# A change to a kernel

A Trainium2 kernel in Tile for eight cores. Each change is traced through the code before it is run; then its result is given, and at the end why.

## The inputs

From the reference program:

~~~python
kernel_name = 'mk_seq_preln_d1_jaxref_r8_15c86d'
~~~

The reference program's inputs, by name, type and shape, before any split over the cores:

~~~text
L0_attn_x: bfloat16 [32, 256, 128]
L0_attn_W_hg: bfloat16 [384, 128]
L0_attn_b_hg: bfloat16 [384]
L0_attn_W_out: bfloat16 [128, 192]
L0_attn_b_out: bfloat16 [128]
L0_attn_h0: bfloat16 [192]
L0_ffn_ln1_g: bfloat16 [128]
L0_ffn_ln1_b: bfloat16 [128]
L0_ffn_ln2_g: bfloat16 [128]
L0_ffn_ln2_b: bfloat16 [128]
L0_ffn_Wq: bfloat16 [128, 128]
L0_ffn_Wk: bfloat16 [128, 128]
L0_ffn_Wv: bfloat16 [128, 128]
L0_ffn_Wo: bfloat16 [128, 128]
L0_ffn_Wg: bfloat16 [128, 8]
L0_ffn_W1: bfloat16 [8, 128, 512]
L0_ffn_b1: bfloat16 [8, 512]
L0_ffn_W2: bfloat16 [8, 512, 128]
L0_ffn_b2: bfloat16 [8, 128]
~~~

## The kernel

This version passes the check below.

~~~python
import math
from concourse import mybir
F32 = mybir.dt.float32
F16 = mybir.dt.float16
BF = mybir.dt.bfloat16
U16 = mybir.dt.uint16
I32 = mybir.dt.int32
ACT = mybir.ActivationFunctionType
ALU = mybir.AluOpType
AX = mybir.AxisListType
EPS = 1e-5
NS = 4
YW = 258
DEN_MAX, DEN_MIN = 5e33, 1e-25
SC = 1.0 / math.sqrt(8.0)
def input_shard_spec():
    ax = ("core_a", "core_b", "hbm")
    return {"L0_attn_x": (ax, None, None), "L0_ffn_W1": (ax, None, None), "L0_ffn_b1": (ax, None)}
LAT = {"PE": 0.18, "ACT": 0.18, "DVE": 0.12, "POOL": 0.15}
SAME = 0.06
TARDY = 0.04
PRI = {"zero": 17.5, "check": 38.4, "ones": 16.9, "pool": -4.2, "gru": -6.9, "wout": 22.9, "h0": -2.8, "vec": 0.3,
       "w1": -1.8, "gather": -3.2, "front": [-1.7, 3.9, 6.3, 9.1], "scores": [7.9, 7.4, 9.3, 8.8], "exps":
       [-8.1, -15.8, -10.5, 8.7], "pvs": [8.3, 9.8, 9.7, 7.5], "post": [6.1, 7.3, 2.6, 4.4], "moe1": [7.8,
       5.7, 6.5, 3.2], "gelu": [0.1, 0.7, 22.4, -17.7], "moe2": [5.4, 4.9, 6.6, -3.3], "combine": [4.0, 8.6,
       25.8, 37.8], "residual": [11.3, 39.7, 19.9, 31.9]}
class Plan:
    def __init__(self, slots):
        self.free = dict.fromkeys(LAT, 0.4)
        self.slots = {k: [(0.0, None)] * n for k, n in slots.items()}
        self.ev = {}
        self.live = []
    def add(self, prio, gen):
        self.live.append([prio, gen, (0.0, None), next(gen)])
    def seen(self, when, eng):
        t, src = when
        return t + (LAT[src] if src != eng else SAME) if src else t
    def ready(self, item):
        _, _, clock, r = item
        deps = [] if r.dep is not None else [clock]
        for d in r.dep or ():
            if d not in self.ev:
                return None
            deps.append(self.ev[d])
        for a in r.acq:
            if not self.slots[a]:
                return None
            deps.append(min(self.slots[a]))
        best = None
        for e, dur in r.on:
            st = max([self.free[e]] + [self.seen(d, e) for d in deps])
            if best is None or st + dur < best[1]:
                best = (st, st + dur, e, dur)
        return best
    def run(self):
        while self.live:
            pick = None
            for item in self.live:
                b = self.ready(item)
                if b is not None and (pick is None or b[0] + TARDY * item[0] < pick[0]):
                    pick = (b[0] + TARDY * item[0], item, b)
            _, item, (st, end, e, dur) = pick
            r = item[3]
            for a in r.acq:
                self.slots[a].remove(min(self.slots[a]))
            self.free[e] = end
            for a in r.rel:
                self.slots[a].append((end, e))
            for k in r.ev:
                self.ev[k] = (end, e)
            item[2] = (end, e)
            try:
                item[3] = item[1].send(e)
            except StopIteration:
                self.live.remove(item)
class R:
    def __init__(self, on, dur=None, dep=None, ev=(), acq=(), rel=()):
        self.on = [(on, dur)] if isinstance(on, str) else on
        self.dep, self.ev = dep, ev
        self.acq, self.rel = acq, rel
def kernel(tc, ins, outs):
    nc = tc.nc
    ins = {k: v[:] for k, v in ins.items()}
    x = ins["L0_attn_x"]
    out = outs[0][:]
    V, S, G, T = nc.vector, nc.scalar, nc.gpsimd, nc.tensor
    with (
        tc.sbuf_pool(name="cst", bufs=1) as cst,
        tc.sbuf_pool(name="wk", bufs=4) as wk,
        tc.sbuf_pool(name="pp", bufs=4) as pp,
        tc.sbuf_pool(name="pr", bufs=12) as pr,
        tc.psum_pool(name="big", bufs=3) as big,
        tc.psum_pool(name="pa", bufs=2) as pa,
    ):
        xs = [cst.tile([128, 2, 128], BF, name=f"x{s}") for s in range(NS)]
        whg = cst.tile([96, 4, 128], BF, name="whg")
        bhg = cst.tile([96, 4], BF, name="bhg")
        h0 = cst.tile([96, 2], BF, name="h0")
        wout = cst.tile([128, 192], BF, name="wout")
        vecs = cst.tile([128, 4], BF, name="vecs")
        wq4 = cst.tile([128, 4, 128], BF, name="wq4")
        wg = cst.tile([128, 8], BF, name="wg")
        w1 = cst.tile([128, 512], BF, name="w1")
        b1 = cst.tile([1, 512], BF, name="b1")
        b2 = cst.tile([8, 128], BF, name="b2")
        w2 = cst.tile([128, 8, 4, 128], BF, name="w2")
        woT = cst.tile([97, 2, 128], BF, name="woT")
        nc.sync.dma_start(out=xs[0][:], in_=x[0].rearrange("(p j) d -> p j d", j=2))
        nc.scalar.dma_start(out=whg[:], in_=ins["L0_attn_W_hg"].rearrange("(c p) d -> p c d", p=96))
        S.preload_act_table(ACT.Exp)
        with nc.allow_non_contiguous_dma("tiny vectors"):
            nc.sync.dma_start(out=bhg[:], in_=ins["L0_attn_b_hg"].rearrange("(c p) -> p c", p=96))
            nc.sync.dma_start(out=xs[1][:], in_=x[1].rearrange("(p j) d -> p j d", j=2))
            nc.sync.dma_start(out=h0[:], in_=ins["L0_attn_h0"].rearrange("(c p) -> p c", p=96))
            nc.sync.dma_start(out=wout[:], in_=ins["L0_attn_W_out"])
            nc.sync.dma_start(out=woT[96:97, 1, :], in_=ins["L0_attn_b_out"].unsqueeze(0))
            for s in range(2, NS):
                nc.sync.dma_start(out=xs[s][:], in_=x[s].rearrange("(p j) d -> p j d", j=2))
            for i, n in enumerate(["L0_ffn_ln1_g", "L0_ffn_ln1_b", "L0_ffn_ln2_g", "L0_ffn_ln2_b"]):
                nc.sync.dma_start(out=vecs[:, i : i + 1], in_=ins[n].unsqueeze(1))
        for i, n in enumerate("qkvo"):
            nc.sync.dma_start(out=wq4[:, i, :], in_=ins["L0_ffn_W" + n])
        nc.sync.dma_start(out=w1[:], in_=ins["L0_ffn_W1"][0])
        nc.sync.dma_start(out=b1[:], in_=ins["L0_ffn_b1"])
        nc.sync.dma_start(out=wg[:], in_=ins["L0_ffn_Wg"])
        nc.sync.dma_start(out=b2[:], in_=ins["L0_ffn_b2"])
        nc.sync.dma_start(out=w2[:], in_=ins["L0_ffn_W2"].rearrange("e (p c) d -> p e c d", c=4))
        nhalf = cst.tile([128, 2], F32, name="nhalf")
        mq = cst.tile([96, 1], F32, name="mq")
        idf = cst.tile([128, 128], F32, name="idf")
        ident = cst.tile([128, 128], F16, name="ident")
        identb = cst.tile([128, 128], BF, name="identb")
        n1 = [cst.tile([128, 2, 128], F16, name=f"n1_{i}") for i in range(NS)]
        n2 = [cst.tile([128, 2, 128], F32, name=f"n2_{i}") for i in range(NS)]
        vaug = [cst.tile([128, 2, 16, 9], F16, name=f"vaug{i}") for i in range(NS)]
        hs = [cst.tile([97, 2, 256], F16, name=f"hs{i}") for i in range(NS)]
        qk = [cst.tile([128, 2, 256], F16, name=f"qk{i}") for i in range(NS)]
        kz = [cst.tile([128, 4, 256], F16, name=f"kz{i}") for i in range(2)] * 2
        qm = [cst.tile([128, 4, 256], F16, name=f"qm{i}") for i in range(NS)]
        x1s = [cst.tile([128, 2, 128], F32, name=f"x1_{i}") for i in range(NS)]
        x2s = [cst.tile([128, 2, 128], F32, name=f"x2_{i}") for i in range(NS)]
        mTs = [cst.tile([128, 2, 128], F16, name=f"mT{i}") for i in range(NS)]
        wts = [cst.tile([128, 2, 8], F32, name=f"wts{i}") for i in range(NS)]
        acs = [cst.tile([128, 2, 128], F32, name=f"ac{i}") for i in range(NS)]
        vecf = cst.tile([128, 4], F32, name="vecf")
        hm = cst.tile([128, 4], F32, name="hm")
        iota8 = cst.tile([128, 2, 8], F32, name="iota8")
        e127 = cst.tile([1, 128], F16, name="e127")
        um = cst.tile([128, 128], F32, name="um")
        A = cst.tile([128, 128], F16, name="A")
        A32 = cst.tile([128, 128], F32, name="A32")
        wg32 = cst.tile([128, 8], F32, name="wg32")
        w1m = cst.tile([128, 4, 128], F16, name="w1m")
        w1f = cst.tile([128, 8, 4, 128], F16, name="w1f")
        wgh = cst.tile([128, 2, 8], F16, name="wgh")
        whc = cst.tile([96, 4, 128], F16, name="whc")
        whT = cst.tile([128, 4, 96], F16, name="whT")
        h0s = cst.tile([96, 2], F32, name="h0s")
        th0 = cst.tile([96, 2], F32, name="th0")
        yo = cst.tile([128, NS, YW], BF, name="yo")
        every = cst.tile([128, NS, 8, YW], BF, name="every")
        recs = cst.tile([128, NS, 2, 16], F32, name="recs")
        ones = cst.tile([128, 1], F32, name="ones")
        rlim = cst.tile([128, 2], F32, name="rlim")
        safe = cst.tile([128, 1], F32, name="safe")
        bad = cst.tile([1, 1], I32, name="bad")
        def cp(eng, o, i):
            if eng == "ACT":
                S.copy(o, i)
            elif eng == "POOL":
                G.tensor_copy(o, i)
            else:
                V.tensor_copy(o, i)
        plan = Plan({"pa": 2, "big": 3, "pp": 12, "h1": 4})
        loaded = {("x", 0): 2.4, "whg": 3.3, ("x", 1): 4.3, "h0": 4.4, "wout": 4.9, ("x", 2): 5.6, ("x", 3): 6.0,
                  "vecs": 8.0, ("w", 0): 8.4, ("w", 1): 8.8, ("w", 2): 9.1, ("w", 3): 9.5, "w1": 9.8, "b1": 10.2,
                  "wg": 10.5, "b2": 10.8, "w2": 14.5}
        loaded.update({(k, -1, 7): 0.0 for k in ("sc", "p", "pc", "h", "g", "y")})
        loaded[("sc", -2, 7)] = 0.0
        plan.ev.update({k: (t, None) for k, t in loaded.items()})
        def VG(eng):
            return V if eng == "DVE" else G
        def prep_pool():
            yield R("POOL", 0.03, ev=["nhalf"])
            G.memset(nhalf[:], -0.5)
            yield R("POOL", 0.03, ev=["mq"])
            G.memset(mq[:], -0.25)
            yield R("POOL", 0.15)
            G.memset(idf[:], 0.0)
            yield R("POOL", 0.03, ev=[("n1one", 0)])
            G.memset(n1[0][:, :, 127:128], 1.0)
            yield R("POOL", 0.5, ev=["idf"])
            G.affine_select(out=idf[:], in_=idf[:], compare_op=ALU.not_equal, fill=1.0, base=0,
                            pattern=[[-1, 128]], channel_multiplier=1)
            yield R("POOL", 0.23, ev=["ident"])
            G.tensor_copy(ident[:], idf[:])
            yield R("POOL", 0.23, ev=["identb"])
            G.tensor_copy(identb[:], idf[:])
            for i in range(1, NS):
                yield R("POOL", 0.03, ev=[("n1one", i)])
                G.memset(n1[i][:, :, 127:128], 1.0)
        def prep_ones():
            for i in range(NS):
                yield R("POOL", 0.24, ev=[("hsone", i)])
                G.memset(hs[i][96:97, 1, :], 1.0)
                yield R("POOL", 0.15, ev=[("vone", i)])
                G.memset(vaug[i][:, :, :, 8:9], 1.0)
                yield R("POOL", 0.03, ev=[("n2one", i)])
                G.memset(n2[i][:, :, 127:128], 1.0)
        def prep_zero():
            for i in range(2):
                e = yield R([("DVE", 0.55), ("POOL", 0.9)], ev=[("kz0", i), ("kz0", i + 2)])
                VG(e).memset(kz[i][:], 0.0)
        def prep_gru():
            for c in (2, 3, 0, 1):
                yield R("DVE", 0.16, dep=["whg"])
                V.tensor_scalar(whc[:, c, 0:127], whg[:, c, 0:127], whg[:, c, 127:128], 2.0 if c < 2 else 1.0,
                                ALU.subtract, ALU.mult)
            yield R("DVE", 0.14, ev=["whc"])
            V.tensor_copy(whc[:, 2:4, 127], bhg[:, 2:4])
            V.tensor_scalar(whc[:, 0:2, 127], bhg[:, 0:2], 2.0, 1.0, ALU.mult, ALU.add)
            yield R("PE", 0.32, dep=["whc", "ident"], acq=["pa"])
            pt = pa.tile([128, 4, 96], F16, name="pt", tag="pa")
            for c in range(4):
                T.transpose(pt[:, c, :], whc[:, c, :], ident[0:96, 0:96])
            yield R("ACT", 0.37, ev=["whT"], rel=["pa"])
            S.copy(whT[:], pt[:])
        def prep_out():
            yield R("PE", 0.21, dep=["wout", "identb"], acq=["pa"])
            pt2 = pa.tile([96, 2, 128], BF, name="pt2", tag="pa")
            for c in range(2):
                T.transpose(pt2[:, c, :], wout[:, 96 * c : 96 * c + 96], identb[:])
            yield R("ACT", 0.26, ev=["woT"], rel=["pa"])
            S.mul(woT[0:96], pt2[:], 0.25)
        def prep_h0():
            yield R("ACT", 0.1, dep=["h0"])
            S.activation(th0[:], h0[:], ACT.Tanh, scale=0.5)
            yield R("DVE", 0.2, ev=["h0s"])
            V.scalar_tensor_tensor(h0s[:], h0[:], 2.0, th0[:], ALU.mult, ALU.max)
            V.tensor_scalar(h0s[:], h0s[:], 1.0, 2.0, ALU.add, ALU.mult)
        def prep_vec():
            yield R("DVE", 0.2, dep=["idf"], ev=["hm"])
            V.reduce_sum(hm[:], idf[:].rearrange("p (r j d) -> p j r d", r=4, j=4), axis=AX.XY)
            yield R("DVE", 0.07, dep=["vecs"], ev=["vecf"])
            V.tensor_copy(vecf[:], vecs[:])
        def prep_moe():
            yield R("POOL", 0.15, dep=["w1", "idf", "vecf"], ev=["iota"])
            G.iota(iota8[:], pattern=[[0, 2], [1, 8]], base=0, channel_multiplier=0, allow_small_or_imprecise_dtypes=True)
            yield R("POOL", 0.25)
            G.memset(e127[:], 0.0)
            G.memset(e127[:, 127:128], 1.0)
            yield R("POOL", 0.3)
            G.affine_select(out=um[:], in_=idf[:], compare_op=ALU.not_equal, fill=-1.0, base=-127,
                            pattern=[[0, 128]], channel_multiplier=1)
            yield R("DVE", 0.27)
            V.tensor_scalar(A32[:], um[:], vecf[:, 2:3], None, ALU.mult)
            V.tensor_copy(A32[:, 127:128], vecf[:, 3:4])
            yield R("POOL", 0.23, ev=["A"])
            G.tensor_copy(A[:], A32[:])
            yield R("PE", 0.97, dep=["A", "b1"], acq=["big"])
            pw = big.tile([128, 512], F32, name="pw", tag="big")
            T.matmul(pw[:], lhsT=A[:], rhs=w1[:], start=True, stop=False)
            T.matmul(pw[:], lhsT=e127[:], rhs=b1[:], start=False, stop=True)
            e = yield R([("ACT", 0.48), ("DVE", 0.6)], rel=["big"], ev=["w1m"])
            cp(e, w1m[:].rearrange("d c p -> d p c"), pw[:].rearrange("d (p c) -> d p c", c=4))
        def prep_moe2():
            yield R("POOL", 1.0, dep=["w1m"], ev=["w1f"])
            with tc.collective(replica_groups=[list(range(8))], shared_outs=[w1f[:]], sems=1) as cc:
                (recv,) = cc.sems
                inc = cc.remote_dma_broadcast_einops(w1f[:], w1m[:], remote_sem=recv, repeat="R p c f -> S p R c f")
                cc.wait_inc(recv, inc, acquire=[w1f[:]])
            yield R("POOL", 0.13, dep=["w1f", "wg"])
            G.tensor_copy(wg32[:], wg[:])
            yield R("PE", 0.43, acq=["pa"])
            pw = pa.tile([128, 8], F32, name="pwg", tag="pa")
            T.matmul(pw[:], lhsT=A32[:], rhs=wg32[:], start=True, stop=True)
            yield R("DVE", 0.2, rel=["pa"], ev=["wgf"])
            V.tensor_copy(wgh[:, 0, :], pw[:])
            V.tensor_tensor(wgh[:, 1, :], pw[:], wgh[:, 0, :], ALU.subtract)
        def stats(src, name):
            st = wk.tile([128, 2, 6], F32, name=f"st{name}")
            mv = wk.tile([128, 2, 2], F32, name=f"mv{name}")
            for j in range(2):
                V.bn_stats(st[:, j, :], src[:, j, :])
            for j in range(2):
                V.bn_aggr(mv[:, j, :], st[:, j, :])
            return mv
        def ev2(act, dve):
            return [("ACT", act), ("DVE", dve)]
        def affine(eng, dst, src, a, b):
            if eng == "ACT":
                S.activation(dst, src, ACT.Copy, scale=a, bias=b)
            else:
                VG(eng).tensor_scalar(dst, src, a, b, ALU.mult, ALU.add)
        def normalise(eng, dst, src, mv, r, w=128):
            if eng == "DVE":
                for j in range(2):
                    V.tensor_scalar(dst[:, j, 0:w], src[:, j, 0:w], mv[:, j, 0:1], r[:, j : j + 1], ALU.subtract, ALU.mult)
            else:
                nmu = wk.tile([128, 2], F32, name="nmu", bufs=8)
                G.tensor_scalar(nmu[:], mv[:, :, 0], -1.0, 0.0, ALU.mult, ALU.add)
                for j in range(2):
                    G.tensor_scalar(dst[:, j, 0:w], src[:, j, 0:w], nmu[:, j : j + 1], r[:, j : j + 1], ALU.add, ALU.mult)
        def front(s):
            warm = 1.0 if s < 2 else 0.65
            yield R("DVE", 0.65, dep=[("x", s), "nhalf"])
            mv = stats(xs[s], "a")
            rs = wk.tile([128, 2], F32, name="rsa")
            V.tensor_scalar(rs[:], mv[:, :, 1], EPS, None, ALU.add)
            yield R("POOL", 0.66)
            G.tensor_tensor(rs[:], rs[:], nhalf[:], ALU.pow)
            e = yield R([("DVE", 0.45), ("POOL", 1.15)], ev=[("n1", s)])
            normalise(e, n1[s], xs[s], mv, rs, 127)
            yield R("PE", 0.21 * warm, acq=["pa"], dep=[("n1", s), ("n1one", s), "ident"])
            pn = pa.tile([128, 2, 128], F16, name="pn", tag="pa")
            for j in range(2):
                T.transpose(pn[:, j, :], n1[s][:, j, :], ident[:])
            e = yield R(ev2(0.26, 0.33), rel=["pa"], ev=[("nT", s)])
            nT = wk.tile([128, 128, 2], F16, name="nT")
            cp(e, nT[:].rearrange("d p j -> d j p"), pn[:])
            nTf = nT[:].rearrange("d p j -> d (p j)")
            if s == 0:
                yield R("PE", 0.43 * warm, dep=[("nT", s), "whT"], acq=["big"], ev=[("hgg", s)])
                hgg = big.tile([96, 2, 256], F32, name="hgg", tag="big")[:]
            else:
                yield R("PE", 0.86 * warm, dep=[("nT", s), "whT"], acq=["big"], ev=[("hgg", s), ("hgh", s)])
                hg = big.tile([96, 4, 256], F32, name="hg", tag="big")
                hgg, hgh = hg[:, 0:2, :], hg[:, 2:4, :]
            for c in range(2):
                T.matmul(hgg[:, c, :], lhsT=whT[:, 2 + c, :], rhs=nTf, start=True, stop=True)
            if s == 0:
                yield R("PE", 0.43 * warm, dep=[("hgg", s)], acq=["big"], ev=[("hgh", s)])
                hgh = big.tile([96, 2, 256], F32, name="hgh", tag="big")[:]
            for c in range(2):
                T.matmul(hgh[:, c, :], lhsT=whT[:, c, :], rhs=nTf, start=True, stop=True)
            yield R("ACT", 0.48, dep=[("hgg", s)], ev=[("tg", s)], rel=["big"] if s == 0 else [])
            tg = wk.tile([96, 2, 256], F16, name="tg")
            S.activation(tg[:], hgg, ACT.Tanh, scale=0.5)
            yield R("ACT", 0.57, ev=[("th", s)], dep=[("hgh", s), "mq"])
            th = wk.tile([96, 2, 256], F16, name="th")
            S.activation(th[:], hgh, ACT.Tanh, scale=0.25, bias=mq[:])
            e = yield R([("DVE", 0.2), ("POOL", 0.59), ("ACT", 0.52)], dep=[("tg", s)], ev=[("z2", s)])
            z2 = wk.tile([96, 2, 256], F16, name="z2")
            affine(e, z2[:], tg[:], 1.0, 1.0)
            e = yield R([("DVE", 0.2), ("POOL", 0.59), ("ACT", 0.52)], dep=[("tg", s)], ev=[("ca", s)])
            ca = wk.tile([96, 2, 256], F16, name="ca")
            affine(e, ca[:], tg[:], -0.5, 0.5)
            yield R("DVE", 0.6, dep=[("th", s)], rel=["big"], ev=[("u", s)])
            u = wk.tile([96, 2, 256], F16, name="u")
            V.scalar_tensor_tensor(u[:], th[:], 1.0, hgh, ALU.add, ALU.max)
            e = yield R([("DVE", 0.34), ("POOL", 1.12)], dep=[("u", s), ("z2", s)], ev=[("cb", s)])
            cb = wk.tile([96, 2, 256], F16, name="cb")
            VG(e).tensor_mul(cb[:], u[:], z2[:])
            for c in range(2):
                yield R("DVE", 0.65, dep=["h0s", ("hsone", s), ("cb", s), ("ca", s)], ev=[("hs", s, c)])
                V.tensor_tensor_scan(hs[s][0:96, c, :], ca[:, c, :], cb[:, c, :], h0s[:, c : c + 1], ALU.mult, ALU.add)
            yield R("PE", 0.43 * warm, acq=["pa"], dep=["woT", ("hs", s, 1)])
            py = pa.tile([128, 2, 128], F32, name="py", tag="pa")
            for j in range(2):
                T.matmul(py[:, j, :], lhsT=hs[s][0:96, 0, j::2], rhs=woT[0:96, 0, :], start=True, stop=False)
                T.matmul(py[:, j, :], lhsT=hs[s][:, 1, j::2], rhs=woT[:, 1, :], start=False, stop=True)
            yield R("DVE", 0.34, rel=["pa"])
            x1 = x1s[s]
            V.tensor_add(x1[:], py[:], xs[s][:])
            yield R("DVE", 0.65)
            mv = stats(x1, "b")
            r2 = wk.tile([128, 2], F32, name="r2")
            V.tensor_scalar(r2[:], mv[:, :, 1], 1.0 + EPS, EPS * EPS, ALU.mult, ALU.add)
            yield R("POOL", 0.66)
            G.tensor_tensor(r2[:], r2[:], nhalf[:], ALU.pow)
            mvs[s] = mv
            plan.add(PRI["residual"][s], residual(s))
            e = yield R([("DVE", 0.51), ("POOL", 1.15)])
            nh = wk.tile([128, 2, 128], F16, name="nh")
            normalise(e, nh, x1, mv, r2)
            yield R("PE", 0.21 * warm, acq=["pa"], ev=[("ph", s)])
            ph = pa.tile([128, 2, 128], F16, name="ph", tag="pa")
            for j in range(2):
                T.transpose(ph[:, j, :], nh[:, j, :], ident[:])
            e = yield R([("DVE", 0.32), ("ACT", 0.47)], rel=["pa"], ev=[("hT", s)], dep=[("ph", s), "vecf"])
            hT = wk.tile([128, 2, 128], F16, name="hT")
            if e == "ACT":
                S.activation(hT[:], ph[:], ACT.Identity, scale=vecf[:, 0:1], bias=vecf[:, 1:2])
            else:
                V.tensor_scalar(hT[:], ph[:], vecf[:, 0:1], vecf[:, 1:2], ALU.mult, ALU.add)
            hTf = hT[:].rearrange("d j p -> d (j p)")
            yield R("PE", 0.64 * warm, acq=["big"], dep=[("hT", s), ("w", 0), ("w", 1), ("w", 2)], ev=[("pq", s)])
            pq = big.tile([128, 4, 256], F32, name="pq", tag="big")
            T.matmul(pq[:, 0, :], lhsT=wq4[:, 0, :], rhs=hTf, start=True, stop=True)
            T.matmul(pq[:, 1, :], lhsT=wq4[:, 1, :], rhs=hTf, start=True, stop=True)
            for j in range(2):
                T.matmul(pq[:, 2, 128 * j : 128 * j + 128], lhsT=hT[:, j, :], rhs=wq4[:, 2, :], start=True, stop=True)
            e = yield R(ev2(0.48, 0.6), ev=[("qk", s)])
            cp(e, qk[s][:], pq[:, 0:2, :])
            for j in range(4):
                e = yield R([("DVE", 0.2), ("POOL", 0.45)], dep=[("qk", s), "hm"], ev=[("qm", s, j)])
                if e == "DVE":
                    V.tensor_scalar(qm[s][:, j, :], qk[s][:, 0, :], hm[:, j : j + 1], None, ALU.mult)
                else:
                    G.tensor_scalar(qm[s][:, j, :], qk[s][:, 0, :], hm[:, j : j + 1], 1.0, ALU.mult, ALU.mult)
                for r in {0: (0, 1), 2: (2, 3)}.get(j, ()):
                    e = yield R([("DVE", 0.13), ("POOL", 0.33)], dep=[("qk", s), ("kz0", s), ("sc", s - 2, 7)], ev=[("kz", s, r)])
                    cp(e, kz[s][32 * r : 32 * r + 32, r, :], qk[s][32 * r : 32 * r + 32, 1, :])
                if j == 0:
                    e = yield R(ev2(0.26, 0.33), rel=["big"], ev=[("vaug", s)], dep=[("vone", s), ("qk", s)])
                    cp(e, vaug[s][:, :, :, 0:8], pq[:, 2, :].rearrange("p (j h d) -> p j h d", j=2, d=8))
        mvs = {}
        def residual(s):
            mv = mvs[s]
            yield R("POOL", 0.16, dep=[("ph", s)])
            r1 = wk.tile([128, 2], F32, name="r1")
            G.tensor_scalar(r1[:], mv[:, :, 1], 1.0, EPS, ALU.mult, ALU.add)
            yield R("POOL", 0.66)
            G.tensor_tensor(r1[:], r1[:], nhalf[:], ALU.pow)
            yield R("POOL", 1.15, ev=[("x2", s, 0), ("x2", s, 1)])
            normalise("POOL", x2s[s], x1s[s], mv, r1)
        pcs, scs, ps = {}, {}, {}
        def heads(hp):
            return [(hp % 4) + 8 * (hp // 4), (hp % 4) + 8 * (hp // 4) + 4]
        def scores(s):
            for hp in range(8):
                yield R("PE", 0.53 if s or hp > 2 else 0.86, acq=["big"],
                        dep=[("qm", s, hp % 4), ("kz", s, 2 * (hp // 4) + 1), ("sc", s, hp - 1) if hp else ("sc", s - 1, 7)],
                        ev=[("sc", s, hp)])
                sc = scs[s, hp] = big.tile([128, 2, 2, 256], F32, name="sc", tag="big")
                for i, h in enumerate(heads(hp)):
                    for kt in range(2):
                        T.matmul(sc[:, i, kt, :], lhsT=kz[s][:, h // 4, 128 * kt : 128 * kt + 128], rhs=qm[s][:, h % 4, :],
                                 start=True, stop=True)
        def exps(s):
            for hp in range(8):
                yield R("ACT", 0.904, acq=["pp"], rel=["big"], dep=[("sc", s, hp), ("p", s, hp - 1) if hp else ("p", s - 1, 7)], ev=[("p", s, hp)])
                p = ps[s, hp] = pr.tile([128, 2, 2, 256], BF, name="p")
                S.activation(p[:], scs[s, hp][:], ACT.Exp, scale=SC)
        def pvs(s):
            for hp in range(8):
                yield R("PE", 0.24, acq=["pa"] if hp == 0 else [], rel=["pp"], dep=[("p", s, hp), ("vaug", s), ("pc", s - 1, 7)], ev=[("pc", s, hp)])
                if hp == 0:
                    pcs[s] = pa.tile([128, 2, 16, 9], F32, name="pc", tag="pa")
                p = ps[s, hp]
                for i, h in enumerate(heads(hp)):
                    for qt in range(2):
                        for kt in range(2):
                            T.matmul(pcs[s][:, qt, h, :], lhsT=p[:, i, kt, 128 * qt : 128 * qt + 128],
                                     rhs=vaug[s][:, kt, h, :], start=(kt == 0), stop=(kt == 1))
        def post(s):
            yield R("DVE", 0.1, dep=[("pc", s, 7)], ev=[("rec", s)])
            pc = pcs[s]
            rec = recs[:, s]
            V.reciprocal(rec, pc[:, :, :, 8])
            yield R("DVE", 0.36, rel=["pa"])
            cx = wk.tile([128, 2, 16, 8], F16, name="cx")
            V.tensor_tensor(cx[:], pc[:, :, :, 0:8], rec.unsqueeze(3).to_broadcast([128, 2, 16, 8]), ALU.mult)
            yield R("PE", 0.21 * 0.65, acq=["pa"])
            pcT = pa.tile([128, 2, 128], F16, name="pcT", tag="pa")
            for j in range(2):
                T.transpose(pcT[:, j, :], cx[:, j].rearrange("p h d -> p (h d)"), ident[:])
            yield R("DVE", 0.33, rel=["pa"])
            cT = wk.tile([128, 2, 128], F16, name="cT")
            V.tensor_copy(cT[:], pcT[:])
            yield R("PE", 0.21 * 0.65, acq=["pa"], ev=[("po", s)])
            po = pa.tile([128, 2, 128], F32, name="po", tag="pa")
            for j in range(2):
                T.matmul(po[:, j, :], lhsT=cT[:, j, :], rhs=wq4[:, 3, :], start=True, stop=True)
            yield R("DVE", 0.34, rel=["pa"], dep=[("po", s), ("x2", s, 1)])
            x3 = wk.tile([128, 2, 128], F32, name="x3")
            V.tensor_add(x3[:], po[:], x2s[s][:])
            yield R("DVE", 0.65)
            mv = stats(x3, "c")
            rs = wk.tile([128, 2], F32, name="rsc")
            V.tensor_scalar(rs[:], mv[:, :, 1], EPS, None, ALU.add)
            yield R("POOL", 0.66, ev=[("rsc", s)])
            G.tensor_tensor(rs[:], rs[:], nhalf[:], ALU.pow)
            e = yield R([("DVE", 0.51), ("POOL", 1.15)], dep=[("rsc", s), ("n2one", s)], ev=[("n2", s)])
            normalise(e, n2[s], x3, mv, rs, 127)
            yield R("POOL", 0.68, dep=[("rsc", s)], ev=[("ac", s)])
            G.tensor_tensor(acs[s][:], x3[:], x1s[s][:], ALU.add)
            yield R("PE", 0.45 * 0.65, acq=["pa"], dep=[("n2", s)])
            pm = pa.tile([128, 2, 128], F32, name="pm", tag="pa")
            for j in range(2):
                T.transpose(pm[:, j, :], n2[s][:, j, :], idf[:])
            e = yield R(ev2(0.26, 0.33), ev=[("mT", s)])
            cp(e, mTs[s][:], pm[:])
            yield R("DVE", 0.34, rel=["pa"], ev=[("mlo", s)])
            mlo = wk.tile([128, 2, 128], F16, name="mlo")
            V.tensor_tensor(mlo[:], pm[:], mTs[s][:], ALU.subtract)
            yield R("PE", 0.4, acq=["pa"], dep=[("mlo", s), ("mT", s), "wgf"])
            pl = pa.tile([128, 2, 8], F32, name="pl", tag="pa")
            for j in range(2):
                T.matmul(pl[:, j, :], lhsT=mTs[s][:, j, :], rhs=wgh[:, 0, :], start=True, stop=False)
                T.matmul(pl[:, j, :], lhsT=mTs[s][:, j, :], rhs=wgh[:, 1, :], start=False, stop=False)
                T.matmul(pl[:, j, :], lhsT=mlo[:, j, :], rhs=wgh[:, 0, :], start=False, stop=True)
            yield R("DVE", 0.07, rel=["pa"])
            lg = wk.tile([128, 2, 8], F32, name="lg")
            V.tensor_copy(lg[:], pl[:])
            yield R("DVE", 0.45, ev=[("dl", s)])
            mx = wk.tile([128, 2, 8], F32, name="mx")
            ix = wk.tile([128, 2, 8], U16, name="ix")
            for j in range(2):
                V.max(mx[:, j, :], lg[:, j, :])
            dl = wk.tile([128, 2], F32, name="dl")
            V.tensor_sub(dl[:], mx[:, :, 0], mx[:, :, 1])
            for j in range(2):
                V.max_index(ix[:, j, :], mx[:, j, :], lg[:, j, :])
            yield R("ACT", 0.1, ev=[("tw", s)])
            tw = wk.tile([128, 2], F32, name="tw")
            S.activation(tw[:], dl[:], ACT.Tanh, scale=0.5)
            yield R("DVE", 0.22, dep=[("dl", s), "iota"])
            ixf = wk.tile([128, 2, 2], F32, name="ixf")
            V.tensor_copy(ixf[:], ix[:, :, 0:2])
            m1 = wk.tile([128, 2, 8], F32, name="m1")
            m2 = wk.tile([128, 2, 8], F32, name="m2")
            V.tensor_tensor(m1[:], iota8[:], ixf[:, :, 0:1].to_broadcast([128, 2, 8]), ALU.is_equal)
            V.tensor_tensor(m2[:], iota8[:], ixf[:, :, 1:2].to_broadcast([128, 2, 8]), ALU.is_equal)
            yield R("DVE", 0.45, dep=[("tw", s)])
            w12 = wk.tile([128, 2, 2], F32, name="w12")
            V.tensor_scalar(w12[:, :, 0], tw[:], 0.5, 0.5, ALU.mult, ALU.add)
            V.tensor_scalar(w12[:, :, 1], tw[:], -0.5, 0.5, ALU.mult, ALU.add)
            V.tensor_mul(m1[:], m1[:], w12[:, :, 0:1].to_broadcast([128, 2, 8]))
            V.tensor_mul(m2[:], m2[:], w12[:, :, 1:2].to_broadcast([128, 2, 8]))
            V.tensor_add(wts[s][:], m1[:], m2[:])
            wh = wk.tile([128, 2, 8], F16, name="wh")
            V.tensor_copy(wh[:], wts[s][:])
            yield R("PE", 0.2 * 0.65, acq=["pa"])
            pwt = pa.tile([8, 2, 128], F16, name="pwt", tag="pa")
            for j in range(2):
                T.transpose(pwt[:, j, :], wh[:, j, :], ident[:])
            yield R("DVE", 0.33, rel=["pa"], ev=[("wT", s)])
            wT = wk.tile([8, 2, 128], F16, name="wT")
            V.tensor_copy(wT[:], pwt[:])
            yield R("PE", 0.21 * 0.65, acq=["pa"], dep=[("wT", s), "b2"], ev=[("pb", s)])
            pb = pa.tile([128, 2, 128], F32, name="pb", tag="pa")
            for j in range(2):
                T.matmul(pb[:, j, :], lhsT=wT[:, j, :], rhs=b2[:], start=True, stop=True)
            yield R("DVE", 0.34, rel=["pa"], ev=[("acb", s)], dep=[("pb", s), ("ac", s)])
            V.tensor_add(acs[s][:], pb[:], acs[s][:])
        phs, h1s, ys = {}, {}, {}
        def moe1(s):
            for e in range(8):
                yield R("PE", 0.54, acq=["big"], dep=[("mT", s), "w1f", ("sc", NS - 1, 7), ("h", s - 1, 7)], ev=[("h", s, e)])
                ph1 = phs[s, e] = big.tile([128, 4, 256], F32, name="ph1", tag="big")
                for c in range(4):
                    T.matmul(ph1[:, c, :], lhsT=w1f[:, e, c, :], rhs=mTs[s][:].rearrange("d j p -> d (j p)"),
                             start=True, stop=True)
        def gelu(s):
            if s == 0:
                yield R("ACT", 1.3, dep=[("p", NS - 1, 7)], ev=["table"])
                S.preload_act_table(ACT.Gelu_apprx_tanh)
            for e in range(8):
                yield R("ACT", 0.904, acq=["h1"], rel=["big"], dep=[("h", s, e), ("g", s - 1, 7), "table"], ev=[("g", s, e)])
                h1 = h1s[s, e] = pp.tile([128, 4, 256], F16, name="h1")
                S.activation(h1[:], phs[s, e][:], ACT.Gelu_apprx_tanh)
        def moe2(s):
            for e in range(8):
                yield R("PE", 0.56, acq=["pa"], rel=["h1"], dep=[("g", s, e), "w2", ("pb", s), ("y", s - 1, 7)], ev=[("y", s, e)])
                h1 = h1s[s, e]
                y2 = ys[s, e] = pa.tile([128, 2, 128], F32, name="y2", tag="pa")
                for j in range(2):
                    for c in range(4):
                        T.matmul(y2[:, j, :], lhsT=h1[:, c, 128 * j : 128 * j + 128], rhs=w2[:, e, c, :],
                                 start=(c == 0), stop=(c == 3))
        def combine(s):
            for e in range(8):
                ac, y2 = acs[s], None
                yield R("DVE", 0.52, rel=["pa"], dep=[("y", s, e), ("acb", s)], ev=[("o", s, e)])
                y2 = ys[s, e]
                for j in range(2):
                    dst = yo[:, s, 128 * j : 128 * j + 128] if e == 7 else ac[:, j, :]
                    V.scalar_tensor_tensor(dst, y2[:, j, :], wts[s][:, j, e : e + 1], ac[:, j, :], ALU.mult, ALU.add)
            yield R("POOL", 1.0, dep=[("o", s, 7), "safe"], ev=[("sent", s)])
            send(s)
        def send(s):
            w = YW if s == 0 else 256
            parts = [slice(0, 64), slice(64, 128)] if s == NS - 1 else [slice(0, 128)]
            dst = out.rearrange("(r s) (p j) d -> s p r (j d)", s=NS, j=2)[s]
            with tc.collective(replica_groups=[list(range(8))], shared_outs=[every[:, s, :, 0:w]], sems=len(parts)) as cc:
                incs = [cc.remote_dma_broadcast_einops(every[h, s, :, 0:w], yo[h, s, 0:w], remote_sem=sem,
                                                       repeat="R p f -> S p R f") for h, sem in zip(parts, cc.sems)]
                for h, sem, inc in zip(parts, cc.sems, incs):
                    cc.wait_inc(sem, inc, acquire=[every[h, s, :, 0:w]])
            for h in parts:
                nc.sync.dma_start(out=dst[h], in_=every[h, s, :, 0:256])
        def check():
            yield R("POOL", 0.1, ev=["ones"])
            G.memset(ones[:], 1.0)
            G.memset(yo[:, 0, 257:258], 0.0)
            yield R("DVE", 0.8, dep=[("rec", i) for i in range(NS)], ev=["safe"])
            rf = recs[:].rearrange("p s j h -> p (s j h)")
            V.tensor_reduce(rlim[:, 0:1], rf, axis=AX.X, op=ALU.min)
            V.tensor_reduce(rlim[:, 1:2], rf, axis=AX.X, op=ALU.max)
            V.tensor_scalar(safe[:], rlim[:, 0:1], 1.0 / DEN_MAX, None, ALU.is_ge)
            V.scalar_tensor_tensor(yo[:, 0, 256:257], rlim[:, 1:2], 1.0 / DEN_MIN, safe[:], ALU.is_le, ALU.mult)
            yield R("DVE", 0.1, dep=[("sent", 0), ("o", 1, 5)])
            V.tensor_reduce(safe[:], every[:, 0, :, 256], axis=AX.X, op=ALU.min)
            yield R("PE", 0.1, dep=["ones", ("y", 2, 0)], acq=["pa"])
            pk = pa.tile([1, 1], F32, name="pk", tag="pa")
            T.matmul(pk[:], lhsT=safe[:], rhs=ones[:], start=True, stop=True)
            yield R("DVE", 0.1, rel=["pa"])
            V.tensor_scalar(bad[:], pk[:], 127.5, None, ALU.is_lt)
        def advance(gen):
            try:
                next(gen)
            except StopIteration:
                pass
        def guarded(s):
            pc = pcs[s] = pa.tile([128, 2, 16, 9], F32, name="pcg", tag="pa")
            for h in range(16):
                r, j = h // 4, h % 4
                for qt in range(2):
                    sq = big.tile([128, 256], F32, name="sq", tag="big")
                    T.matmul(sq[:], lhsT=qm[s][32 * r : 32 * r + 32, j, 128 * qt : 128 * qt + 128],
                             rhs=qk[s][32 * r : 32 * r + 32, 1, :], start=True, stop=True)
                    nm = wk.tile([128, 1], F32, name="nm")
                    V.reduce_max(nm[:], sq[:], axis=AX.X)
                    V.tensor_scalar(nm[:], nm[:], -SC, None, ALU.mult)
                    pq = wk.tile([128, 256], BF, name="pqg")
                    S.activation(pq[:], sq[:], ACT.Exp, scale=SC, bias=nm[:])
                    pt = big.tile([128, 2, 128], BF, name="ptg", tag="big")
                    for kt in range(2):
                        T.transpose(pt[:, kt, :], pq[:, 128 * kt : 128 * kt + 128], identb[:])
                    pk = wk.tile([128, 2, 128], BF, name="pkg")
                    V.tensor_copy(pk[:], pt[:])
                    for kt in range(2):
                        T.matmul(pc[:, qt, h, :], lhsT=pk[:, kt, :], rhs=vaug[s][:, kt, h, :],
                                 start=(kt == 0), stop=(kt == 1))
            for _ in post(s):
                pass
            stages = [moe1(s), gelu(s), moe2(s), combine(s)]
            for g in stages:
                advance(g)
            if s == 0:
                advance(stages[1])
            for e in range(8):
                for g in stages:
                    advance(g)
            advance(stages[3])
        plan.add(PRI["pool"], prep_pool())
        plan.add(PRI["ones"], prep_ones())
        plan.add(PRI["zero"], prep_zero())
        plan.add(PRI["gru"], prep_gru())
        plan.add(PRI["wout"], prep_out())
        plan.add(PRI["h0"], prep_h0())
        plan.add(PRI["vec"], prep_vec())
        for s in range(NS):
            plan.add(PRI["front"][s], front(s))
            plan.add(PRI["scores"][s], scores(s))
            plan.add(PRI["exps"][s], exps(s))
            plan.add(PRI["pvs"][s], pvs(s))
            plan.add(PRI["post"][s], post(s))
            plan.add(PRI["moe1"][s], moe1(s))
            plan.add(PRI["gelu"][s], gelu(s))
            plan.add(PRI["moe2"][s], moe2(s))
            plan.add(PRI["combine"][s], combine(s))
        plan.add(PRI["check"], check())
        plan.add(PRI["w1"], prep_moe())
        plan.add(PRI["gather"], prep_moe2())
        E = mybir.EngineType
        with tc.manual_schedule(engines={E.PE, E.Activation, E.DVE, E.Pool}):
            plan.run()
        flagged = nc.values_load(bad[0:1, 0:1], min_val=0, max_val=1,
                                 skip_runtime_bounds_check_because="a comparison gives 0 or 1")
        with tc.If(flagged > 0, preferred_fallthrough_block=False):
            for s in range(NS):
                guarded(s)
~~~

## The check

Each version is built for the chip and then run in the instruction-level simulator with its race detector on. The run must end, and the outputs must be finite and agree with the reference within bounds. A version can fail by a data race, a semaphore race, a deadlock, NaN or inf, wrong values, a read of memory that it has not written, or a refusal by the build. The simulator fills memory that was never written with NaN and refuses most reads of bytes that still belong to an earlier tile. Tile gives a tile its slot at its first write; tiles of one tag take their slots in the order in which the code first writes them, while other ready work may be reordered; a deadlock over slots is found when the kernel is built. The race detector takes semaphore waits and drains, with what follows from them, as order. Queue order serves between TensorE's matmuls and transposes, except in the row-tile case below; on another engine it does not order a compute instruction's write after an earlier compute instruction's read, whatever the distance. It also counts as data races, when nothing orders them, two engines on one PSUM bank and 32-partition quadrant, reads included; two matmuls from different row tiles of one tiling mode into one bank and quadrant; and two Pool instructions in which different Q7 cores both read or both write the same 16 partitions, the cores being counted from each operand's start partition. A wait on an engine's compute instruction covers its earlier compute instructions. Most reads of SBUF or PSUM bytes last written under another tensor's name are refused, padding included.

## Change 1, to the kernel above

~~~diff
--- before.py
+++ after.py
@@ -161,6 +161,7 @@
         every = cst.tile([128, NS, 8, YW], BF, name="every")
         recs = cst.tile([128, NS, 2, 16], F32, name="recs")
         ones = cst.tile([128, 1], F32, name="ones")
+        ebase = cst.tile([128, 1], F32, name="ebase")
         rlim = cst.tile([128, 2], F32, name="rlim")
         safe = cst.tile([128, 1], F32, name="safe")
         bad = cst.tile([1, 1], I32, name="bad")
@@ -200,6 +201,8 @@
                 yield R("POOL", 0.03, ev=[("n1one", i)])
                 G.memset(n1[i][:, :, 127:128], 1.0)
         def prep_ones():
+            yield R("POOL", 0.1, ev=["ebase"])
+            G.memset(ebase[:], math.exp(SC))
             for i in range(NS):
                 yield R("POOL", 0.24, ev=[("hsone", i)])
                 G.memset(hs[i][96:97, 1, :], 1.0)
@@ -429,9 +432,14 @@
                                  start=True, stop=True)
         def exps(s):
             for hp in range(8):
-                yield R("ACT", 0.904, acq=["pp"], rel=["big"], dep=[("sc", s, hp), ("p", s, hp - 1) if hp else ("p", s - 1, 7)], ev=[("p", s, hp)])
+                on = [("ACT", 0.904), ("POOL", 1.3)] if hp in (2, 5) else [("ACT", 0.904)]
+                e = yield R(on, acq=["pp"], rel=["big"], dep=[("sc", s, hp), "ebase"], ev=[("p", s, hp)])
                 p = ps[s, hp] = pr.tile([128, 2, 2, 256], BF, name="p")
-                S.activation(p[:], scs[s, hp][:], ACT.Exp, scale=SC)
+                if e == "POOL":
+                    G.tensor_tensor(p[:].rearrange("p i k q -> p (i k q)"), ebase[:].to_broadcast([128, 1024]),
+                                    scs[s, hp][:].rearrange("p i k q -> p (i k q)"), ALU.pow)
+                else:
+                    S.activation(p[:], scs[s, hp][:], ACT.Exp, scale=SC)
         def pvs(s):
             for hp in range(8):
                 yield R("PE", 0.24, acq=["pa"] if hp == 0 else [], rel=["pp"], dep=[("p", s, hp), ("vaug", s), ("pc", s - 1, 7)], ev=[("pc", s, hp)])
~~~

### Trace

1. Hunks in order.
 - Hunk 1 adds `ebase`, an SBUF constant tile [128, 1] F32 in `cst`.
 - Hunk 2 adds a step at the head of `prep_ones`: `G.memset(ebase[:], math.exp(SC))`, event "ebase".
 - Hunk 3 alters `exps`: for hp 2 and 5 the step may go to ACT (0.904) or POOL (1.3); the dependency on the previous "p" event becomes "ebase"; the POOL branch is `G.tensor_tensor(..., ALU.pow)`, which reads `ebase` and `scs[s, hp]` and writes `p` (tag p in `pr`, 12 slots).

2. Is `ebase` written before it is read? The only writer is the new memset over all 128 partitions and the one column, under the name `ebase`. Every `exps` step lists "ebase" in `dep`; `ready` returns None while a dependency is missing from `self.ev`. So the memset is emitted before any read. Writer and reader are both Pool; each core reads the partitions that it wrote itself. A 4-byte column adds next to nothing to SBUF. This closes.

3. Does the arithmetic hold? exp(SC) raised to the score x is exp(SC·x), which is what `S.activation(p[:], ..., ACT.Exp, scale=SC)` gives. SC = 1/sqrt(8) = 0.3536, so the base is about 1.424, positive, and pow is defined for negative scores. Shapes: `p` is [128, 2, 2, 256], flattened to [128, 1024]; the broadcast `ebase` is [128, 1024]; the score tile is flattened likewise. These agree.

4. Does losing the ("p", s, hp-1) dependency break the emission order? One generator per s yields hp 0 to 7 in turn, and scores are chained by ("sc", s, hp-1) and ("sc", s-1, 7). With the old link gone, an `exps(s+1)` step might be emitted before ("p", s, 7). Each step still takes its own `scs[s, hp]` and its own `pr` tile, and `pvs` waits for its own ("p", s, hp) event. `plan.ev` only steers emission; Tile adds the actual waits. The `pp` count of 12 matches the 12 slots of `pr`. `gelu(0)` waits on ("p", 3, 7) for its table step, and every earlier score had to be issued before ("sc", 3, 7). A leftover exp of an earlier s could at most change the table sequence. No fault is established here.

5. Where does the second input of the POOL branch live? `sc = scs[s, hp] = big.tile([128, 2, 2, 256], F32, name="sc", tag="big")`, and `big` is `tc.psum_pool(name="big", bufs=3)`. It is 4 KiB per partition, two PSUM banks, written by `T.matmul`. So `G.tensor_tensor` is a GpSimd instruction with a PSUM operand. The Trainium skill's PSUM page states that GpSimd can never touch PSUM, and that a GpSimd op with a PSUM operand fails the BIR verifier. The other Pool uses take SBUF only: for example, `cp` for "POOL" serves `kz` from `qk`, `normalise` works on `xs`, `x1s` and `x3`, and the pow calls use `rs`, `r2`, `r1` and `nhalf`.

6. Is the POOL branch ever taken? `ready` keeps the engine with the smallest finish. In a run of exps limited by ACT, let exp hp start at t on ACT. It ends at t+0.904 and frees a `big` slot; PE sees that 0.18 later and finishes scores hp+3 by about t+1.61, visible at about t+1.79. ACT then is busy with hp+1 and hp+2 until about t+2.71, so on ACT the step finishes at about t+3.62. On a free POOL it finishes at about t+1.79+1.3 = t+3.09. POOL wins by about half a microsecond.

7. Might POOL always be busy at those moments? There are 2 candidates in each of 4 sequences, 8 in all. At s = 0, `front` steps and `residual` of later sequences occupy POOL, and `hg` and `pq` take `big` slots, so ACT may win there. For the last sequence the fronts must largely be over, and POOL holds only scattered 0.66 to 1.15 steps of `post` and `residual`. All 8 going to ACT is improbable. The exact plan was not computed.

8. Weighing: initialisation, arithmetic and shapes close. The one fault is the PSUM operand on GpSimd, met while the kernel is built, before any simulation. It depends only on the plan choosing POOL at least once, which step 6 makes very likely. The forecast is a refusal by the build.

Verdict before the run: the build refuses it (chance of passing: 3 in 100).

### Result

The version was refused by the build.

~~~text
ValueError: I-685 (InstTensorTensor): ins[1], tensor 'sc_679', is in PSUM, which the Pool engine (nc.gpsimd) cannot read or write, and the compiler refuses it. Issue this instruction on nc.vector or nc.scalar, or give it a tensor in SBUF
~~~

## Trying a fix

Step 5 found this fault. In the message, `sc_679` is the score tile from the PSUM pool `big`, `ins[1]` is the exponent operand of the `ALU.pow` call, and I-685 is that Pool instruction. The exponent must first be copied to SBUF by an engine that reads PSUM.

~~~diff
--- before.py
+++ after.py
@@ -433,12 +433,17 @@
         def exps(s):
             for hp in range(8):
-                on = [("ACT", 0.904), ("POOL", 1.3)] if hp in (2, 5) else [("ACT", 0.904)]
-                e = yield R(on, acq=["pp"], rel=["big"], dep=[("sc", s, hp), "ebase"], ev=[("p", s, hp)])
-                p = ps[s, hp] = pr.tile([128, 2, 2, 256], BF, name="p")
-                if e == "POOL":
+                on = [("ACT", 0.904), ("DVE", 1.2)] if hp in (2, 5) else [("ACT", 0.904)]
+                e = yield R(on, acq=["pp"], rel=["big"], dep=[("sc", s, hp), "ebase"], ev=[("e", s, hp)])
+                if e == "DVE":
+                    sx = wk.tile([128, 1024], F32, name="sx")
+                    V.tensor_copy(sx[:], scs[s, hp][:].rearrange("p i k q -> p (i k q)"))
+                    yield R("POOL", 1.3, ev=[("p", s, hp)])
+                    p = ps[s, hp] = pr.tile([128, 2, 2, 256], BF, name="p")
                     G.tensor_tensor(p[:].rearrange("p i k q -> p (i k q)"), ebase[:].to_broadcast([128, 1024]),
-                                    scs[s, hp][:].rearrange("p i k q -> p (i k q)"), ALU.pow)
+                                    sx[:], ALU.pow)
                 else:
+                    p = ps[s, hp] = pr.tile([128, 2, 2, 256], BF, name="p")
                     S.activation(p[:], scs[s, hp][:], ACT.Exp, scale=SC)
+                    plan.ev["p", s, hp] = plan.ev["e", s, hp]
         def pvs(s):
             for hp in range(8):
~~~

The Vector engine reads `sc` and writes `sx` in SBUF, so both inputs of the pow are SBUF tensors. The event for `p` appears only once its writer is due, so `pvs` stays behind it. Four slots of `sx` serve four generators with one live tile each and add 16 KiB per partition to roughly 172 KiB. Left over are the pow's values and the looser order of `p` tiles across sequences, neither likely to fail. Chance of passing: 80 in 100.

The patched version passed the check.

The pass shows that the program which the new plan builds keeps its slots, space and values within the check; the patched version was not run on a chip. The patch cures the fault. It spends a copy on DVE and four `sx` slots, and the choice is now ACT or DVE, with the power on Pool after DVE. The result does not show how often DVE is picked, or that it is picked at all; the path through `sx` is tested only if it is. No other place needs mending.

## Why change 1 failed

The deciding rule is that GpSimd can neither read nor write PSUM; the Trainium skill's PSUM page states it. Before the change, the score tile was read by `S.activation(p[:], scs[s, hp][:], ACT.Exp, scale=SC)` on ScalarE, which may read PSUM.

On a chip. The build refuses this version, so no program exists and nothing reaches a chip.

The trace in hindsight. The forecast was right, and step 5 decided it. The numbers of step 6 recount: 0.904 + 0.18 + 0.53 + 0.18 = 1.794, plus 1.3 is 3.094 on POOL, against 4 × 0.904 = 3.616 on ACT. Step 7's range of 0.66 to 1.15 leaves out the 0.16 step of `residual`. Steps 6 and 7 rested on an idealised run and an uncomputed plan; the refusal settles that POOL was picked at least once. It does not settle the doubt of step 4, the dropped `("p", s, hp - 1)` link, but the patched version drops that link too and passed the check.

To carry over. When a change lets an instruction run on Pool, find the pool behind each operand: one tile from a `psum_pool` is enough for the build to refuse it, if the plan picks Pool even once.
